# A change to a kernel

A Trainium2 kernel in raw Bass. Each change is traced through the code before it is run; then its result is given, and at the end why.

## The inputs

The reference program's inputs, by name, type and shape:

~~~text
x: float32 [6250, 64]
src: int32 [200000]
dst: int32 [200000]
edge_attr_64: float32 [200000, 64]
L0_gnn_Wl1: float32 [64, 64]
L0_gnn_bl1: float32 [64]
L0_gnn_Wr1: float32 [64, 64]
L0_gnn_br1: float32 [64]
L0_gnn_We1: float32 [64, 64]
L0_gnn_att1: float32 [64]
L0_gnn_bo1: float32 [64]
L0_gnn_Wl2: float32 [64, 64]
L0_gnn_bl2: float32 [64]
L0_gnn_Wr2: float32 [64, 64]
L0_gnn_br2: float32 [64]
L0_gnn_We2: float32 [64, 64]
L0_gnn_att2: float32 [64]
L0_gnn_bo2: float32 [64]
L0_gnn_Wskip: float32 [64, 64]
L0_gnn_bskip: float32 [64]
L1_gnn_eps: float32 []
L1_gnn_W1: float32 [64, 64]
L1_gnn_b1: float32 [64]
L1_gnn_W2: float32 [64, 64]
L1_gnn_b2: float32 [64]
L1_gnn_gamma: float32 [64]
L1_gnn_beta: float32 [64]
L2_gnn_qk_w: float32 [64, 64]
L2_gnn_qk_b: float32 [64]
L2_gnn_v_w: float32 [64, 64]
L2_gnn_v_b: float32 [64]
L2_gnn_o_w: float32 [64, 64]
L2_gnn_o_b: float32 [64]
L2_gnn_ln_g: float32 [64]
L2_gnn_ln_b: float32 [64]
L3_gnn_W1: float32 [64, 128]
L3_gnn_b1: float32 [128]
L3_gnn_W2: float32 [128, 64]
L3_gnn_b2: float32 [64]
~~~

## The kernel

This version passes the check below. Parts that the changes do not touch are left out, as marked.

~~~python
import concourse.bass as bass
from concourse import mybir
from contextlib import ExitStack
import numpy as np
F32 = mybir.dt.float32
BF16 = mybir.dt.bfloat16
I32 = mybir.dt.int32
I16 = mybir.dt.int16
ALU = mybir.AluOpType
ACT = mybir.ActivationFunctionType
AX = mybir.AxisListType
P = 128
N = 6250
D = 64
E = 200000
NT = -(-N // P)
NP = NT * P
GE = 512
GC = GE // P
NG = -(-E // GE)
EP = NG * GE
NGC = -(-NG // P)
# ... lines 23 to 29 stand in the diff
VTAB = VCOLS * P
IDLE = HB - 1
NCH = EP // P
WD = 8
PACK = 1024
SLOTS = 3
SPARE = 2
NW = NP // WD
WT = P // WD
WOVEN = NW // 2 // RING
NWC = -(-NW // P)
NWP = NWC * P
NCC = -(-NCH // P)
CODE = 128
BIAS = 1 << 15
FREE = 16
ROW = D
XR = 3 * D
LOADS = 5
FAR = 1.0e30
CEIL = 1.0e29
EPS = 1.0e-5
class Kit:
    def __init__(self, nc, ctx):
        self.nc, self.ctx = nc, ctx
    def sb(self, name, shape, dt=F32, ctx=None):
        return (ctx or self.ctx).enter_context(self.nc.sbuf_tensor(name, shape, dt))
    def ps(self, name, shape, dt=F32, ctx=None):
        return (ctx or self.ctx).enter_context(self.nc.psum_tensor(name, shape, dt))
    def sem(self, name):
        self.sems.append(self.held.enter_context(self.nc.semaphore(name)))
        return self.sems[-1]
def phase(build_phase):
    def phased(nc, k, *args, **kw):
        k.held, k.sems = ExitStack(), []
        build_phase(nc, k, *args, **kw)
        with nc.Block() as block:
            @block.gpsimd
            def _(pool):
                for sem in k.sems:
                    pool.sem_clear(sem)
# ... lines 71 to 75 left out
def load_nodes(nc, k, x_d, x_sb, ident, identb, iota_node, ones):
    s_x, s_z, s_pool = k.sem("x_loaded"), k.sem("x_zeroed"), k.sem("const_made")
    full = N // P
    with nc.Block() as block:
# ... lines 80 to 90 left out
        def _(pool):
            pool.memset(ident[:], 0.0).then_inc(s_pool, 1)
            pool.wait_ge(s_pool, 1)
            pool.affine_select(out=ident[:], in_=ident[:], compare_op=ALU.not_equal, fill=1.0, base=0,
# ... lines 95 to 107 left out
def layer_norm(nc, k, tag, src, dst, tmp, st, relu_in=False, relu_out=False, add_to=None):
    s_var, s_sd = k.sem(tag + "_var"), k.sem(tag + "_sd")
    mean, var, sd, rs = (st[:, j, :] for j in range(4))
    with nc.Block() as block:
        @block.vector
        def _(dve):
# ... lines 114 to 118 left out
            dve.tensor_scalar(mean[:, 0:NT], mean[:, 0:NT], 1.0 / D, None, ALU.mult)
            dve.drain()
            dve.tensor_tensor(dst[:], src[:], per_node(mean), ALU.subtract)
            dve.drain()
            dve.tensor_tensor(tmp[:], dst[:], dst[:], ALU.mult)
# ... lines 124 to 126 left out
            dve.tensor_scalar(var[:, 0:NT], var[:, 0:NT], 1.0 / D, EPS, ALU.mult, ALU.add).then_inc(s_var, 1)
# ... lines 128 to 130 left out
            dve.tensor_tensor(dst[:], dst[:], per_node(rs), ALU.mult)
# ... lines 132 to 143 left out
def linear(nc, k, tag, h, w_d, width, out, ident):
    s_w, s_one = k.sem(tag + "_w"), k.sem(tag + "_one")
    s_stage, s_tr, s_ht, s_mm = (k.sem(tag + x) for x in ("_staged", "_turned", "_ht", "_mm"))
    s_out = k.sem(tag + "_out")
    with ExitStack() as own:
# ... lines 149 to 151 left out
        turned = k.ps(tag + "_tp", [P, 1024], F32, own)
# ... lines 153 to 158 left out
        def _(dve):
            dve.memset(ht[D:D + 1, :], 1.0).then_inc(s_one, 1)
            with dve.Fori(0, NT // TB) as i:
                dve.tensor_copy(stage[:], h[:, bass.ds(i * TB, TB), :]).then_inc(s_stage, 1)
                dve.wait_ge(s_mm, i + 1)
                dve.tensor_copy(out[:, bass.ds(i * TB, TB), 0:width],
                                made[:, 0:TB * P].rearrange("p (t f) -> p t f", f=P)[:, :, 0:width]).then_inc(s_out, 1)
        @block.tensor
        def _(pe):
            pe.wait_ge(s_w, 16)
            pe.wait_ge(s_one, 1)
            with pe.Fori(0, NT // TB) as i:
                pe.wait_ge(s_stage, i + 1)
                pe.nop(nofuse=True)
                for j in range(TB):
                    last = pe.transpose(turned[0:D, j * P:(j + 1) * P], stage[:, j, :], ident[:])
# ... lines 175 to 181 left out
        def _(act):
            with act.Fori(0, NT // TB) as i:
                act.wait_ge(s_tr, i + 1)
                act.activation(ht[0:D, :], turned[0:D, 0:TB * P], ACT.Copy).then_inc(s_ht, 1)
@phase
def visit_list(nc, k, dstr_d, dst16_d, code_d, turns_sb, scr_d, ident):
    s_in, s_pad, s_16, s_mm, s_rt, s_bc = (k.sem("vl_" + x) for x in ("in", "pad", "i16", "minmax", "round", "bcast"))
    s_code, s_tr, s_c, s_out, s_io = (k.sem("vl_" + x) for x in ("code", "turned", "codei", "stored", "iota"))
    full = NG // P
    with ExitStack() as own:
        sb = lambda n, s, d=F32: k.sb("vl_" + n, s, d, own)
        dst = sb("dst", [P, NGC, GE], I32)
        dst16 = sb("dst16", [P, NGC, GE], I16)
# ... lines 195 to 204 left out
        step = sb("step", [P, NGP])
# ... lines 206 to 217 left out
        def _(sp):
            sp.wait_ge(s_pad, 1)
            rows = dstr_d.rearrange("(g e) -> g e", e=GE)
# ... lines 221 to 223 left out
            rows16 = dst16_d.rearrange("(g e) -> g e", e=GE)
# ... lines 225 to 241 left out
        def _(dve):
# ... lines 243 to 258 left out
            dve.tensor_tensor(whole[:, 1, :], whole[:, 1, :], whole[:, 0, :], ALU.subtract)
            dve.tensor_tensor(fits[:], lohi[:, 1, :], lohi[:, 0, :], ALU.subtract)
            dve.tensor_scalar(whole[:, 0, :], whole[:, 0, :], 2.0, None, ALU.mult)
# ... lines 262 to 266 left out
            dve.tensor_tensor(lohi[:, 0, :], lohi[:, 0, :], fits[:], ALU.mult)
            dve.tensor_tensor(whole[:], whole[:], parted[:].unsqueeze(1).to_broadcast([P, 2, NGC]), ALU.mult)
# ... lines 269 to 278 left out
            dve.tensor_tensor(starts[:], ends[:], table[:, 1, :], ALU.subtract)
            dve.drain()
            dve.scalar_tensor_tensor(base[:], starts[:], 2.0, table[:, 0, :], ALU.mult, ALU.subtract)
            dve.drain()
            dve.tensor_tensor(step[:, 1:NGP], base[:, 1:NGP], base[:, 0:NGP - 1], ALU.subtract)
            dve.tensor_copy(step[:, 0:1], base[:, 0:1])
            dve.tensor_scalar(turns_f[:, 0:1], ends[:, NGP - 1:NGP], float(DRAIN + RING - 1), None, ALU.add)
            dve.tensor_scalar(turns_f[:, 1:2], ends[:, NGP - 1:NGP], float(DRAIN + RING - 1 + P), None, ALU.add)
# ... lines 287 to 289 left out
            dve.tensor_scalar(turns_sb[:], cols_i[:, 0:1], RING.bit_length() - 1, None, ALU.arith_shift_right)
# ... lines 291 to 293 left out
            cols = dve.value_load(cols_i[0:1, 1:2], min_val=1, max_val=VCOLS)
            with dve.Fori(0, cols) as j:
                dve.tensor_scalar(junk[:], ends[:], rank[:, bass.ds(j, 1)], 0.0, ALU.is_le, ALU.add,
                                  accum_out=grp[:, bass.ds(j, 1)])
                dve.drain()
                dve.scalar_tensor_tensor(junk[:], starts[:], rank[:, bass.ds(j, 1)], step[:], ALU.is_le, ALU.mult,
                                         accum_out=off[:, bass.ds(j, 1)])
                dve.drain()
            dve.tensor_scalar(ok[:], rank[:], ends[:, NGP - 1:NGP], None, ALU.is_lt)
            dve.scalar_tensor_tensor(off[:], rank[:], 2.0, off[:], ALU.mult, ALU.subtract)
# ... lines 304 to 306 left out
            dve.scalar_tensor_tensor(grp[:], grp[:], float(CODE), off[:], ALU.mult, ALU.add)
            dve.drain()
            dve.tensor_tensor(grp[:], grp[:], ok[:], ALU.mult)
# ... lines 310 to 321 left out
def split3(dve, src, parts, rest):
    dve.tensor_copy(parts(0), src)
    dve.drain()
    dve.tensor_tensor(rest, src, parts(0), ALU.subtract)
# ... lines 326 to 328 left out
    dve.tensor_tensor(rest, rest, parts(1), ALU.subtract)
# ... lines 330 to 332 left out
class Counting:
    def __init__(self, k, ctx):
        sb = lambda n, s, d=F32: k.sb("adj_" + n, s, d, ctx)
# ... lines 336 to 343 left out
        self.tiles = sb("tiles", [P, 2, NT, WT, WD], BF16)
@phase
def adjacency_plan(nc, k, dstr_d, srcc_d, dstc_d, mm_d, wt_d, plan):
    s_in, s_mm, s_rt, s_bc, s_win, s_wt, s_tab = (k.sem("adj_" + x) for x in
                                                  ("in", "mm", "round", "bcast", "win", "wt", "tab"))
    s_cols, s_iota, s_set = k.sem("adj_cols"), k.sem("adj_iota"), k.sem("adj_set")
# ... lines 350 to 352 left out
    with ExitStack() as prep:
# ... lines 354 to 400 left out
        def _(dve):
# ... lines 402 to 417 left out
            dve.scalar_tensor_tensor(key[:, 0:NCH], key[:, 0:NCH], float(NT), part[:], ALU.mult, ALU.add)
            dve.wait_ge(s_iota, 1)
            dve.tensor_scalar(down[:], up[:], -1.0, BIG + 1.0, ALU.mult, ALU.add)
# ... lines 421 to 423 left out
            for a in range(NWC):
                dve.tensor_scalar(junk[:], ranges[:, 1, 0:NCH], wlo[:, a:a + 1], None, ALU.is_ge)
                dve.drain()
                dve.scalar_tensor_tensor(cond[:], ranges[:, 0, 0:NCH], whi[:, a:a + 1], junk[:], ALU.is_le, ALU.mult)
                dve.drain()
                dve.tensor_tensor_reduce(junk[:], cond[:], down[:], 1.0, 0.0, ALU.mult, ALU.max, accum_out=first[:, a:a + 1])
                dve.drain()
                dve.tensor_tensor_reduce(junk[:], cond[:], up[:], 1.0, 0.0, ALU.mult, ALU.max, accum_out=last[:, a:a + 1])
                dve.drain()
            dve.tensor_scalar(first[:], first[:], -1.0, BIG, ALU.mult, ALU.add)
# ... lines 434 to 439 left out
            dve.tensor_tensor(last[:], last[:], first[:], ALU.subtract)
# ... lines 441 to 447 left out
            dve.scalar_tensor_tensor(first[:], first[:], float(PACK), last[:], ALU.mult, ALU.add)
# ... lines 449 to 452 left out
def gat_tables(nc, k, tag, xlr, rows_d, xr_d):
    s_row, s_xr, s_out = k.sem(tag + "_rows"), k.sem(tag + "_xr"), k.sem(tag + "_rows_out")
# ... lines 455 to 458 left out
        none = k.sb(tag + "_none", [HALF, XR], BF16, own)
        block = own.enter_context(nc.Block())
        @block.vector
        def _(dve):
            dve.memset(none[:], 0.0)
            dve.tensor_copy(rows[:], xlr[:, :, 0:D])
            dve.drain().then_inc(s_row, 1)
            split3(dve, xlr[:, :, D:2 * D], lambda j: xr3[:, :, j, :], rest[:])
            dve.drain().then_inc(s_xr, 1)
        @block.sync
        def _(sp):
            sp.wait_ge(s_row, 1)
            sp.dma_start(rows_d.rearrange("(t p) f -> p t f", p=P), rows[:]).then_inc(s_out, 16)
            sp.dma_start(xr_d[HB:HB + 1, :, :].rearrange("b p f -> (b p) f"), none[:]).then_inc(s_out, 16)
            sp.wait_ge(s_xr, 1)
            for j in range(2):
                sp.dma_start(xr_d[0:HB, :, :].rearrange("(t b) p f -> b p t f", b=2)[j],
                             xr3[HALF * j:HALF * (j + 1), :, :, :].rearrange("p t q f -> p t (q f)")).then_inc(s_out, 16)
            sp.wait_ge(s_out, 64)
@phase
def gat_edges(nc, k, tag, ea_d, src_d, dst16_d, code_d, rows_d, xr_d, we_d, att_d, acc, top, ident,
# ... lines 480 to 487 stand in the diff
    s_used = [k.sem(f"{tag}_used_{x}") for x in ("first", "even", "odd")]
    s_window, s_empty, s_stored = (k.sem(f"{tag}_{x}") for x in ("window", "emptied", "stored"))
    w_first = second * (NW // 2)
    s_set, s_tab, s_w = k.sem(tag + "_set"), k.sem(tag + "_tab"), k.sem(tag + "_wts")
    def count(name, step, visit_delay):
        return step - visit_delay + delay[name] + 1 + FREE
    def window_chunks(eng, regs, w):
        eng.reg_load(regs[1], plan.wtab[0:1, bass.ds(w, 1)])
        eng.reg_alu(regs[0], regs[1], PACK.bit_length() - 1, ALU.logical_shift_right)
        eng.reg_alu(regs[1], regs[1], PACK - 1, ALU.bitwise_and)
        return eng.snap(regs[1], min_val=1, max_val=NCH // 2)
    with ExitStack() as own:
        sb = lambda n, sh, d=F32: k.sb(f"{tag}_{n}", sh, d, own)
        codes = sb("codes", [1, VTAB], I16)
        idx = sb("idx", [P, RING, GC], I32)
# ... lines 503 to 518 stand in the diff
        none = sb("none", [P, WD * NT], BF16)
        att = sb("att", [P, 2, P])
        mps = [k.ps(f"{tag}_mps{j}", [P, 512], F32, own) for j in range(2)]
        sps = [k.ps(f"{tag}_sps{j}", [P, 512], F32, own) for j in range(2)]
        tps = k.ps(f"{tag}_tps", [P, 512], F32, own)
        aps = k.ps(f"{tag}_aps", [P, 512], F32, own)
        counts = [k.ps(f"{tag}_counts{j}", [P, 512], F32, own) for j in range(2)]
        block = own.enter_context(nc.Block())
        @block.sync
        def _(sp):
            sp.dma_start(codes[:], code_d.rearrange("(a b) -> a b", a=1)).then_inc(s_tab, 16)
            sp.dma_start(we[:], we_d).then_inc(s_w, 16)
            sp.dma_start(att[:], att_d).then_inc(s_w, 16)
            sp.wait_ge(s_tab, 16)
            sp.wait_ge(s_set, 3)
            group = sp.alloc_register(tag + "_group")
            pair = sp.alloc_register(tag + "_sp_pair")
            half = [sp.alloc_register(f"{tag}_half{j}") for j in range(2)]
            turns = sp.value_load(turns_sb[0:1, 0:1], min_val=1, max_val=VTAB // RING)
            with sp.Fori(0, turns) as i:
                for u in range(RING):
                    step = i * RING + u
                    if u % 2 == 0:
                        sp.reg_load(pair, words[0:1, bass.ds(i * (RING // 2) + u // 2, 1)])
                    sp.reg_alu(group, pair, CODE.bit_length() - 1 + 16 * (u % 2), ALU.logical_shift_right)
                    sp.reg_add(group, group, BIAS // CODE)
                    sp.reg_alu(group, group, 2 * BIAS // CODE - 1, ALU.bitwise_and)
                    g = sp.snap(group, min_val=0, max_val=NG - 1)
                    sp.reg_alu(half[1], pair, 16 * (u % 2), ALU.logical_shift_right)
                    sp.reg_alu(half[1], half[1], CODE - 1, ALU.bitwise_and)
                    sp.reg_add(half[0], half[1], 1)
                    sp.reg_alu(half[0], half[0], CODE - 2, ALU.bitwise_and)
# ... lines 551 to 557 stand in the diff
                    for j in range(2):
                        sp.dma_start(xr[HALF * j:HALF * (j + 1), u, :],
                                     xr_d[bass.ds(blocks[j], 1), :, :]).then_inc(s_ld[u], 16)
        @block.gpsimd
        def _(pool):
            turns = pool.value_load(turns_sb[0:1, 0:1], min_val=1, max_val=VTAB // RING)
            pool.wait_ge(s_set, 3)
# ... lines 565 to 570 stand in the diff
                                                bass.IndirectOffsetOnAxis(ap=idx[:, u, c:c + 1], axis=0)
                                                ).then_inc(s_g[u], 16)
        @block.vector
        def _(dve):
            dve.memset(rows[:], 1.0)
            dve.memset(hit[:], 0.0)
            dve.memset(none[:], 0.0)
            dve.memset(xr[:], 0.0)
            dve.memset(miss[:], FAR)
            dve.memset(relu[:], 0.0)
            dve.memset(ea[:], 0.0)
            dve.memset(masked[:], FAR)
# ... lines 583 to 593 stand in the diff
            for n in ("masked", "relu", "top", "acc"):
                dve.sem_inc(s[n], FREE)
            dve.wait_ge(s_set, 3)
# ... lines 597 to 603 stand in the diff
            pair_turn, here = dve.alloc_register(tag + "_dve_pairs"), dve.alloc_register(tag + "_dve_chunk")
            span = [here, dve.alloc_register(tag + "_dve_span")]
            dve.reg_mov(pair_turn, 1)
            def hot(slot, w):
                c = dve.snap(here, min_val=0, max_val=NCH + SPARE - 1)
                dve.tensor_scalar(plan.hot_lo[:, slot, :], plan.iota_lo[:], plan.low[:, bass.ds(c, 1)], None, ALU.is_equal)
                dve.tensor_scalar(plan.hot_key[:, slot, :], plan.iota_key[:], plan.winbase[:, bass.ds(w, 1)],
                                  plan.key[:, bass.ds(c, 1)], ALU.add, ALU.is_equal).then_inc(s_hot[slot], 1)
            def count_edges(step):
                w = step + w_first
                pairs = window_chunks(dve, span, w)
                dve.wait_ge(s_used[0], step + 1)
                hot(0, w)
                with dve.Fori(0, pairs):
                    turn = dve.snap(pair_turn, min_val=1, max_val=1 << 24)
                    for b in range(2):
                        dve.reg_add(here, here, 1)
                        dve.wait_ge(s_used[1 + b], turn)
                        hot(1 + b, w)
# ... lines 623 to 676 stand in the diff
            for n in ("fifth", "weight", "evac"):
                act.sem_inc(s[n], FREE)
            act.sem_inc(s_set, 1)
            act.wait_ge(s_set, 3)
            turns = act.value_load(turns_sb[0:1, 0:1], min_val=1, max_val=VTAB // RING)
# ... lines 682 to 701 stand in the diff
                to = plan.tiles[:, bass.ds(slot, 1), :, part, :]
                act.activation(to.rearrange("p a h d -> p (a h) d"),
                               counts[u % 2][:, 0:WD * NT].rearrange("p (d h) -> p h d", h=NT), ACT.Copy).then_inc(s_empty, 1)
            def store(step, turn, to, what):
                act.wait_ge(s_empty, step + 3)
                act.wait_ge(s_stored, turn)
                act.dma_start(to, what).then_inc(s_stored, 16)
            half = NT // 2
            def half_tile(first_step, slot):
                a = WT // 2 * second
                for u in range(RING):
                    visit(first_step + u, u)
                    empty(first_step + u, u, slot, a + u)
                with nc.allow_non_contiguous_dma(reason="half a tile, once"):
                    store(first_step + RING - 1, (half * (1 - second)) * 16 + 16,
                          adj_d[half, :, :].rearrange("p (h w d) -> p h (w d)", w=WT, d=WD)[:, :, a * WD:(a + WT // 2) * WD],
                          plan.tiles[:, slot, :, a:a + WT // 2, :].rearrange("p h w d -> p h (w d)"))
            if second:
                half_tile(0, 1)
            with act.Fori(0, half) as i:
                slot = act.snap(i & 1, min_val=0, max_val=1)
                for u in range(2 * RING):
                    step = i * (2 * RING) + (u + RING * second)
                    visit(step, u)
                    empty(step, u, slot, u)
                store(step, (i + second) * 16 + 16,
                      adj_d[bass.ds(i + (half + 1) * second, 1), :, :].rearrange("a p f -> (a p) f"),
                      plan.tiles[:, bass.ds(slot, 1), :, :, :].rearrange("p a h w d -> p (a h w d)"))
            if not second:
                half_tile(half * 2 * RING, 0)
            with act.Fori(WOVEN, turns) as i:
                for u in range(RING):
                    visit(i * RING + u, u)
            act.wait_ge(s_stored, (half + 1) * 16 + 16)
        @block.tensor
        def _(pe):
            pe.wait_ge(s_w, 32)
            for n in ("message", "score", "turned", "sum"):
                pe.sem_inc(s[n], FREE)
            pe.sem_inc(s_set, 1)
            pe.wait_ge(s_set, 3)
            turns = pe.value_load(turns_sb[0:1, 0:1], min_val=1, max_val=VTAB // RING)
            for sem in s_used:
                pe.sem_inc(sem, 1)
            pair_turn = pe.alloc_register(tag + "_pe_pairs")
            span = [pe.alloc_register(f"{tag}_pe_span{j}") for j in range(2)]
            pe.reg_mov(pair_turn, 1)
            def count_edges(step, bank):
                def add(slot, start):
                    return pe.matmul(bank[:, 0:WD * NT], plan.hot_lo[:, slot, :], plan.hot_key[:, slot, :], start=start,
                                     stop=False)
                pairs = window_chunks(pe, span, step + w_first)
                pe.wait_ge(s_empty, step + 1)
                pe.wait_ge(s_hot[0], step + 1)
                add(0, True).then_inc(s_used[0], 1)
                with pe.Fori(0, pairs):
                    turn = pe.snap(pair_turn, min_val=1, max_val=1 << 24)
                    for b in range(2):
                        pe.wait_ge(s_hot[1 + b], turn)
                        add(1 + b, False).then_inc(s_used[1 + b], 1)
                    pe.reg_add(pair_turn, pair_turn, 1)
                pe.matmul(bank[:, 0:WD * NT], none[:, 0:P], none[:], start=False, stop=True).then_inc(s_window, 1)
# ... lines 764 to 799 stand in the diff
                    last.then_inc(s["sum"], 1)
            with pe.Fori(0, WOVEN) as i:
                turn(i, True)
            with pe.Fori(WOVEN, turns) as i:
                turn(i, False)
@phase
def gat_merge(nc, k, tag, acc, top):
    s_diff, s_exp = k.sem(tag + "_merge_diff"), k.sem(tag + "_merge_exp")
    with ExitStack() as own:
        odd = k.sb(tag + "_odd_top", [P, NT], F32, own)
        both = k.sb(tag + "_both_top", [P, NT], F32, own)
        fall = k.sb(tag + "_merge_fall", [P, 2, NT], F32, own)
        wide = acc[:].rearrange("p (t b) f -> p t b f", b=2)
        tops = top[:].rearrange("p (t b) -> p t b", b=2)
        scale = lambda p, j, a: fall[p, j, a:NT].unsqueeze(2).to_broadcast([p.stop - p.start, NT - a, D + 1])
        low, high, every = slice(0, HALF), slice(HALF, P), slice(0, P)
        block = own.enter_context(nc.Block())
        @block.vector
        def _(dve):
            dve.memset(odd[:], CEIL)
            dve.drain()
# ... lines 821 to 825 left out
            dve.tensor_tensor(fall[:, 0, :], both[:], tops[:, :, 0], ALU.subtract)
            dve.tensor_tensor(fall[:, 1, :], both[:], odd[:], ALU.subtract)
            dve.drain().then_inc(s_diff, 1)
            dve.wait_ge(s_exp, 1)
            dve.tensor_tensor(wide[:, :, 0, :], wide[:, :, 0, :], scale(every, 0, 0), ALU.mult)
            dve.tensor_tensor(wide[low, 0:NT - 1, 1, :], wide[low, 0:NT - 1, 1, :], scale(low, 1, 1), ALU.mult)
            dve.tensor_tensor(wide[high, :, 1, :], wide[high, :, 1, :], scale(high, 1, 0), ALU.mult)
# ... lines 833 to 836 left out
        def _(act):
            act.wait_ge(s_diff, 1)
            act.activation(fall[:], fall[:], ACT.Exp).then_inc(s_exp, 1)
def gat_mean(nc, k, acc, out, bias_sb, st, add=None):
    with nc.Block() as block:
        @block.vector
        def _(dve):
            whole = acc[:].rearrange("p (t b) f -> p t b f", b=2)[:, :, 0, :]
# ... lines 845 to 848 left out
            dve.tensor_tensor(out[:], whole[:, :, 0:D], per_node(st[:, 1, :]), ALU.mult)
# ... lines 850 to 855 left out
def propagate(nc, k, tag, adj_d, parts, out, deg):
    PIECE = 7
    NPC = NT // PIECE
    s_in = [k.sem(f"{tag}_in{j}") for j in range(NPC)]
    s_mm, s_st, s_out, s_use = (k.sem(tag + x) for x in ("_mm", "_staged", "_out", "_used"))
    W = 3 * D + 1
    with ExitStack() as own:
# ... lines 863 to 868 left out
        def _(sp):
            with sp.Fori(0, NT) as t:
                for c in range(NPC):
                    sp.wait_ge(s_use, t * NPC + (c + 1))
                    sp.dma_start(adj[:, c, :], adj_d[bass.ds(t, 1), :, c * PIECE * P:(c + 1) * PIECE * P]).then_inc(s_in[c], 16)
        @block.tensor
        def _(pe):
            pe.sem_inc(s_use, NPC)
# ... lines 877 to 885 left out
            with pe.Fori(0, NT // 2) as i:
# ... lines 887 to 890 left out
        def _(act):
            act.sem_inc(s_st, 2)
            def tile(t, b):
                act.wait_ge(s_use, t * NPC + 2 * NPC)
                act.wait_ge(s_out, t + 1)
                act.activation(stage[:, b, :], banks[b][:, 0:W], ACT.Copy).then_inc(s_st, 1)
            with act.Fori(0, NT // 2) as i:
# ... lines 898 to 901 left out
        def _(dve):
            dve.sem_inc(s_out, 2)
            def tile(t, b):
                dve.wait_ge(s_st, t + 3)
                dve.tensor_tensor(tmp[:, b, :], stage[:, b, D:2 * D], stage[:, b, 2 * D:3 * D], ALU.add)
                if deg is not None:
                    dve.tensor_copy(deg[:, bass.ds(t, 1)], stage[:, b, 3 * D:W])
                dve.drain()
                dve.tensor_tensor(out[:, bass.ds(t, 1), :].rearrange("p a f -> p (a f)"), stage[:, b, 0:D],
                                  tmp[:, b, :], ALU.add).then_inc(s_out, 1)
            with dve.Fori(0, NT // 2) as i:
# ... lines 913 to 915 left out
def to_parts(nc, k, tag, src, parts, scale=None):
    with ExitStack() as own:
# ... lines 918 to 920 left out
        def _(dve):
            if scale is not None:
                dve.tensor_tensor(src[:], src[:], per_node(scale), ALU.mult)
# ... lines 924 to 927 left out
def mlp(nc, k, tag, h, wa_d, hid, wb_d, bias_row, out, ident):
    s_w, s_one, s_stage, s_tr, s_ht, s_m1, s_h2, s_mm = (k.sem(tag + x) for x in (
# ... lines 930 to 933 left out
    with ExitStack() as own:
# ... lines 935 to 939 left out
        turned = k.ps(tag + "_tp", [P, 1024], F32, own)
# ... lines 941 to 948 left out
        def _(dve):
# ... lines 950 to 953 left out
            with dve.Fori(0, NT // TB) as i:
                dve.tensor_copy(stage[:], h[:, bass.ds(i * TB, TB), :]).then_inc(s_stage, 1)
                dve.wait_ge(s_mm, i + 1)
                dve.nop(nofuse=True)
                dve.tensor_copy(out[:, bass.ds(i * TB, TB), 0:D],
# ... lines 959 to 961 left out
        def _(pe):
            pe.wait_ge(s_w, 32)
            pe.wait_ge(s_one, 1)
            with pe.Fori(0, NT // TB) as i:
                pe.wait_ge(s_stage, i + 1)
                pe.nop(nofuse=True)
                for j in range(TB):
                    last = pe.transpose(turned[0:D, j * P:(j + 1) * P], stage[:, j, :], ident[:])
# ... lines 970 to 979 left out
        def _(act):
            with act.Fori(0, NT // TB) as i:
                act.wait_ge(s_tr, i + 1)
                act.activation(ht[0:D, :], turned[0:D, 0:nodes], ACT.Copy).then_inc(s_ht, 1)
# ... lines 984 to 986 left out
def batch_norm(nc, k, z, h, x, ones, gb_d):
    s_g, s_sq, s_mm, s_var, s_sd, s_row, s_bp = (k.sem("bn_" + n) for n in
                                                 ("gb", "sq", "sums", "var", "sd", "row", "bcast"))
    lastp = N - (NT - 1) * P
    with ExitStack() as own:
        sb = lambda n, s: k.sb("bn_" + n, s, F32, own)
# ... lines 993 to 996 left out
        row = sb("row", [1, 2, D])
# ... lines 998 to 1003 left out
        def _(sp):
            sp.dma_start(gb[:], gb_d.rearrange("(o a) b -> o a b", o=1)).then_inc(s_g, 16)
        @block.vector
        def _(dve):
            dve.memset(sums[:], 0.0)
            dve.tensor_tensor(sq[:], z[:], z[:], ALU.mult)
# ... lines 1010 to 1015 left out
            dve.tensor_scalar(bc[:, 0, :], tot[:, 0:D], 1.0 / N, None, ALU.mult)
            dve.drain()
            dve.tensor_tensor(z[:], z[:], wide(bc[:, 0, :]), ALU.subtract)
            dve.drain()
            dve.tensor_tensor(sq[:], z[:], z[:], ALU.mult)
# ... lines 1021 to 1026 left out
            dve.tensor_scalar(st[:, 0, :], tot[0:1, 64:64 + D], 1.0 / N, EPS, ALU.mult, ALU.add).then_inc(s_var, 1)
            dve.wait_ge(s_sd, 1)
            dve.reciprocal(st[:, 2, :], st[:, 1, :])
            dve.wait_ge(s_g, 16)
            dve.drain()
            dve.tensor_tensor(row[:, 0, :], st[:, 2, :], gb[:, 0, :], ALU.mult)
# ... lines 1033 to 1037 left out
            dve.tensor_tensor(z[:], z[:], wide(bc[:, 0, :]), ALU.mult)
# ... lines 1039 to 1056 left out
def attention(nc, k, adj_d, qkv, out, identb):
# ... lines 1058 to 1065 left out
    s_set, s_tr, s_qt = k.sem("at_set"), k.sem("at_turned"), k.sem("at_qt")
    s_in = [k.sem(f"at_in{j}") for j in range(2)]
    s_q, s_s, s_e, s_w, s_sum, s_out = (k.sem("at_" + n) for n in ("query", "score", "exp", "weight", "sum", "out"))
    with ExitStack() as own:
# ... lines 1070 to 1072 left out
        with ExitStack() as prep:
            split = k.sb("at_split", [P, NT, 3, D], BF16, prep)
            stage = k.sb("at_stage", [P, 5, P], BF16, prep)
            turned = k.ps("at_turned", [P, 5, P], BF16, prep)
            block = prep.enter_context(nc.Block())
            @block.vector
            def _(dve):
# ... lines 1080 to 1085 left out
                with dve.Fori(0, NT) as t:
                    dve.tensor_copy(halves[:, 0:3, :], split[:, bass.ds(t, 1), :, :].rearrange("p t c f -> p (t c) f"))
# ... lines 1088 to 1093 left out
                    dve.nop(nofuse=True)
                    dve.tensor_copy(src[:, :, bass.ds(t, 1), :].rearrange("p a t n -> p a (t n)"), turned[:, 0:2, :])
                    dve.tensor_copy(ask[:, bass.ds(t, 1), :, :].rearrange("p t c n -> p (t c) n"), turned[:, 2:5, :])
                    dve.drain()
            @block.tensor
            def _(pe):
                with pe.Fori(0, NT) as t:
                    pe.wait_ge(s_set, t + 1)
                    pe.nop(nofuse=True)
                    for j in range(5):
                        last = pe.transpose(turned[:, j, :], stage[:, j, :], identb[:])
# ... lines 1105 to 1110 left out
        sps = [k.ps(f"at_s{j}", [P, 512], F32, own) for j in range(4)]
# ... lines 1112 to 1114 left out
        def _(sp):
            def tile(t, n, b):
                sp.wait_ge(s_out, t + 1)
                sp.dma_start(adj[:, b, :], adj_d[bass.ds(t, 1), :, :].rearrange("a p f -> (a p) f")).then_inc(s_in[b], 16)
            with sp.Fori(0, NT // 2) as i:
# ... lines 1120 to 1123 left out
        def _(pe):
            pe.sem_inc(s_sum, FREE)
            def tile(t, b):
# ... lines 1127 to 1135 left out
                for j, (a, z) in enumerate(quads):
                    pe.wait_ge(s_e, t * NQD + (back(j) + 1 + FREE))
                    for c in range(a, z):
                        to = sps[j % 4][:, (c - a) * P:(c - a + 1) * P]
# ... lines 1140 to 1147 left out
            with pe.Fori(0, NT // 2) as i:
# ... lines 1149 to 1152 left out
        def _(act):
            act.sem_inc(s_e, FREE)
            def tile(t, b):
                for j, (a, z) in enumerate(quads):
                    act.wait_ge(s_s, t * NQD + (j + 1))
                    act.wait_ge(s_w, t * NQD + (back(j) + 1 + FREE))
                    act.activation(ex[:, j % 4, 0:(z - a) * P], sps[j % 4][:, 0:(z - a) * P], ACT.Exp,
                                   scale=1.0 / 8.0).then_inc(s_e, 1)
            with act.Fori(0, NT // 2) as i:
# ... lines 1162 to 1165 left out
        def _(dve):
            dve.sem_inc(s_w, FREE)
            dve.sem_inc(s_out, 2)
            dve.tensor_copy(query[:, 0, :, :], ask[:, 0, :, :]).then_inc(s_q, 1)
            def tile(t, n, b, more):
                if more:
                    dve.tensor_copy(query[:, 1 - b, :, :], ask[:, bass.ds(t + 1, 1), :, :].rearrange("p a c n -> p (a c) n")).then_inc(s_q, 1)
                dve.wait_ge(s_in[b], n * 16 + 16)
                for j, (a, z) in enumerate(quads):
# ... lines 1175 to 1180 left out
                    dve.tensor_tensor(wt[:, j % 4, 0:w], e, adj[:, b, a * P:z * P], ALU.mult).then_inc(s_w, 1)
# ... lines 1182 to 1186 left out
                dve.tensor_scalar(out[:, bass.ds(t, 1), :].rearrange("p a f -> p (a f)"), ops[b][:, 0:D], den[:, 1:2],
                                  None, ALU.mult).then_inc(s_out, 1)
            with dve.Fori(0, NT // 2) as i:
# ... lines 1190 to 1192 left out
def add_wide(nc, k, x, y, scale=None, shift=None, relu=False):
    with nc.Block() as block:
        @block.vector
        def _(dve):
            if scale is not None:
                dve.tensor_tensor(y[:], y[:], scale[:].unsqueeze(1).to_broadcast([P, NT, D]), ALU.mult)
# ... lines 1199 to 1202 left out
def gin_input(nc, k, z, h, eps_sb):
    with nc.Block() as block:
        @block.vector
        def _(dve):
            dve.tensor_scalar(eps_sb[:], eps_sb[:], 1.0, None, ALU.add)
            dve.drain()
            dve.scalar_tensor_tensor(z[:], h[:], eps_sb[:, 0:1], z[:], ALU.mult, ALU.add)
@phase
def degree_scale(nc, k, deg, dinv):
    s_d, s_r = k.sem("deg_plus"), k.sem("deg_root")
# ... lines 1213 to 1222 left out
def gcn_output(nc, k, z, y, dinv, bias=None, x=None):
    with nc.Block() as block:
        @block.vector
        def _(dve):
            dve.tensor_tensor(z[:], z[:], y[:], ALU.add)
            dve.drain()
            dve.tensor_tensor(z[:], z[:], per_node(dinv), ALU.mult)
            if bias is not None:
                dve.drain()
                dve.tensor_tensor(z[:], z[:], bias[:].unsqueeze(1).to_broadcast([P, NT, D]), ALU.add)
# ... lines 1233 to 1235 left out
def build(nc, ins, out_d, stage):
    ctx = ExitStack()
    with ctx:
# ... lines 1239 to 1248 left out
        node = lambda n, c, w=D, d=F32: k.sb(n, [P, NT, w], d, c)
        x = node("x_sb", ctx)
        h = node("h_sb", ctx)
# ... lines 1252 to 1255 left out
        turns = k.sb("turns", [P, 1], I32)
# ... lines 1257 to 1261 left out
        visit_list(nc, k, ins["dst_row"], dst16_d, code_d, turns, scr_d, ident)
        def norm(tag, src, dst, **kw):
            with ExitStack() as own:
                layer_norm(nc, k, tag, src, dst, node(tag + "_tmp", own), stats, **kw)
        norm("ln0", x, h, relu_out=True)
        with ExitStack() as lay:
            plan = Counting(k, lay)
            adjacency_plan(nc, k, ins["dst_row"], ins["src_c"], ins["dst_c"], mm_d, wt_d, plan)
            g = node("g_sb", lay)
            for n in (1, 2):
                tag = f"gat{n}"
                with ExitStack() as edges:
                    with ExitStack() as own:
                        xlr = node(tag + "_xlr", own, 2 * D)
                        linear(nc, k, tag + "_lin", h if n == 1 else g, ins[f"wlr{n}"], 2 * D, xlr, ident)
                        gat_tables(nc, k, tag + "_tab", xlr, rows_d, xr_d)
                    acc = k.sb(tag + "_acc", [P, HB, D + 1], F32, edges)
                    top = k.sb(tag + "_top", [P, HB], F32, edges)
                    gat_edges(nc, k, tag, ins["ea"], ins["src_g"], dst16_d.rearrange("(g e) -> g e", e=GE), code_d,
                              rows_d, xr_d, ins[f"we{n}"], ins[f"att{n}"], acc, top, ident, iota_node, turns, plan, adj_d, n - 1)
                    gat_merge(nc, k, tag, acc, top)
                    if n == 1:
                        gat_mean(nc, k, acc, g, vec["bo1"], stats)
                    else:
                        with ExitStack() as own:
                            skip = node("skip", own)
                            linear(nc, k, "skip", h, ins["wskip"], D, skip, ident)
                            gat_mean(nc, k, acc, g, vec["bo2"], stats, skip)
# ... lines 1290 to 1298 left out
        parts = node("parts", ctx, 3 * D + 1, BF16)
        z = node("z_sb", ctx)
# ... lines 1301 to 1310 left out
        with ExitStack() as own:
            qkv = node("qkv", own, 2 * D)
# ... lines 1313 to 1322 left out
        to_parts(nc, k, "gcn1", h, parts, scale=dinv)
# ... lines 1324 to 1326 left out
        to_parts(nc, k, "gcn2", h, parts, scale=dinv)
# ... lines 1328 to 1336 left out
def load_vectors(nc, k, ins, vec, eps_sb):
    s = k.sem("vectors_in")
# ... lines 1339 to 1346 left out
def store_nodes(nc, k, x, out_d):
    s = k.sem("stored")
# ... lines 1349 to 1355 left out
def lay_out(i):
# ... lines 1357 to 1362 left out
    o["src_g"] = src.reshape(NG, GC, P).transpose(0, 2, 1)
    o["src_c"] = src.reshape(EP // P, P).T
    o["dst_c"] = dst.reshape(EP // P, P).T
    o["ea"] = ea.reshape(NG, 2, GE // 2, D).transpose(0, 1, 3, 2).reshape(NG, P, GE // 2)
# ... lines 1367 to 1404 left out
~~~

## The check

Each version is built for the chip and then run in the instruction-level simulator with its race detector on. The run must end, and the outputs must be finite and agree with the reference within bounds. A version can fail by a data race, a semaphore race, a deadlock, NaN or inf, wrong values, a read of memory that it has not written, or a refusal by the build. The simulator fills memory that was never written with NaN and refuses most reads of bytes that still belong to an earlier tile.

## Change 1, to the kernel above

~~~diff
--- before.py
+++ after.py
@@ -23,7 +23,8 @@
 NGP = NGC * P
 TB = 7
 RING = 8
-DRAIN = 5
+DRAIN = 4
+TURN = 4
 HB = 2 * NT
 HALF = P // 2
 VCOLS = -(-(NG * NT + 2 * RING + DRAIN) // P)
@@ -480,8 +481,9 @@
               iota_node, turns_sb, plan, adj_d, second):
     names = ("masked", "message", "fifth", "relu", "score", "top", "weight", "turned", "evac", "sum", "acc")
     s = {n: k.sem(f"{tag}_{n}") for n in names}
-    delay = {"masked": 0, "message": 1, "fifth": 1, "relu": 1, "score": 2, "top": 2, "weight": 2, "turned": 3,
-             "evac": 3, "sum": 4, "acc": 5}
+    delay = {"masked": 0, "message": 0, "fifth": 0, "relu": 1, "score": 1, "top": 2, "weight": 2, "turned": 2, "evac": 2,
+             "sum": 3, "acc": 4}
+    s_loaded = k.sem(tag + "_loaded")
     s_ld = [k.sem(f"{tag}_in{j}") for j in range(RING)]
     s_g = [k.ctx.enter_context(nc.semaphore(f"{tag}_rows{j}")) for j in range(RING)]
     s_hot = [k.sem(f"{tag}_hot_{x}") for x in ("first", "even", "odd")]
@@ -503,16 +505,15 @@
         rows = sb("rows", [P, RING, GC, D + 1])
         dstb = sb("dstb", [P, RING, GE], I16)
         ea = sb("ea", [P, RING, GE // 2])
-        hit = sb("hit", [P, 2, GE], BF16)
+        hit = sb("hit", [P, 4, GE], BF16)
         miss = sb("miss", [P, 4, GE], BF16)
         xr = sb("xr", [P, RING, XR], BF16)
         relu = sb("relu", [P, 2, GE // 2])
         masked = sb("masked", [P, 2, GE])
         wts = sb("weights", [P, 2, GE])
         wtsT = sb("weightsT", [P, 2, GE])
-        gmax = sb("gmax", [P, 2])
         newtop = sb("newtop", [P, 2])
-        fall = sb("fall", [P, 2])
+        oldtop = sb("oldtop", [P, 4])
         shrink = sb("shrink", [P, 4])
         words = codes[:].bitcast(I32)
         we = sb("we", [P, P])
@@ -551,7 +552,7 @@
                     sp.reg_alu(half[1], half[1], CODE - 2, ALU.bitwise_and)
                     sp.reg_add(half[1], half[1], 1)
                     blocks = [sp.snap(half[0], min_val=0, max_val=HB), sp.snap(half[1], min_val=1, max_val=HB - 1)]
-                    sp.wait_ge(s["sum"], count("sum", step, RING))
+                    sp.wait_ge(s["message"], count("message", step, RING))
                     sp.dma_start(idx[:, u, :], src_d[bass.ds(g, 1), :, :]).then_inc(s_ld[u], 16)
                     sp.dma_start(dstb[:, u, :], dst16_d[bass.ds(g, 1), :].to_broadcast([P, GE])).then_inc(s_ld[u], 16)
                     sp.dma_start(ea[:, u, :], ea_d[bass.ds(g, 1), :, :]).then_inc(s_ld[u], 16)
@@ -565,6 +566,8 @@
             with pool.Fori(0, turns) as i:
                 for u in range(RING):
                     pool.wait_ge(s_ld[u], i * (16 * LOADS) + 16 * LOADS)
+                    pool.sem_inc(s_loaded, 1)
+                    pool.wait_ge(s["sum"], count("sum", i * RING + u, RING))
                     pool.nop(nofuse=True)
                     for c in range(GC):
                         pool.indirect_dma_start(rows[:, u, c, 0:ROW], None, rows_d,
@@ -583,11 +586,13 @@
             dve.memset(wts[:], 0.0)
             dve.memset(wtsT[:], 0.0)
             dve.memset(newtop[:], 0.0)
-            dve.memset(fall[:], 0.0)
+            dve.memset(oldtop[:], 0.0)
             dve.memset(shrink[:], 0.0)
             dve.memset(acc[:], 0.0)
             dve.memset(top[:], CEIL)
             dve.memset(aps[:, 0:D + 1], 0.0)
+            dve.memset(mps[1][:, 0:GE // 2], 0.0)
+            dve.memset(sps[0][:], 0.0)
             dve.wait_ge(s_w, 32)
             dve.tensor_scalar(att[:], att[:], -1.0, None, ALU.mult)
             dve.drain().then_inc(s_set, 1)
@@ -597,7 +602,7 @@
             dve.wait_ge(s_tab, 16)
             turns = dve.value_load(turns_sb[0:1, 0:1], min_val=1, max_val=VTAB // RING)
             carry = [dve.alloc_register(f"{tag}_t{j}") for j in range(DRAIN)]
-            fresh = [dve.alloc_register(f"{tag}_f{j}") for j in range(RING)]
+            fresh = [dve.alloc_register(f"{tag}_f{j}") for j in range(TURN)]
             pair = dve.alloc_register(tag + "_dve_pair")
             for r in carry:
                 dve.reg_mov(r, IDLE)
@@ -623,54 +628,49 @@
                     dve.reg_add(pair_turn, pair_turn, 1)
             def turn(i, woven):
                 tiles = [dve.snap(r, min_val=0, max_val=IDLE) for r in carry]
-                for u in range(RING):
-                    step = i * RING + u
+                for u in range(TURN):
+                    step = i * TURN + u
                     if u % 2 == 0:
-                        dve.reg_load(pair, words[0:1, bass.ds(i * (RING // 2) + u // 2, 1)])
+                        dve.reg_load(pair, words[0:1, bass.ds(i * (TURN // 2) + u // 2, 1)])
                     else:
                         dve.reg_alu(pair, pair, 16, ALU.logical_shift_right)
                     dve.reg_alu(fresh[u], pair, CODE - 1, ALU.bitwise_and)
                     tiles.append(dve.snap(fresh[u], min_val=0, max_val=IDLE))
                     t = tiles[-1]
-                    tm, ta = tiles[-3], tiles[-6]
+                    tm, ta = tiles[-3], tiles[-5]
                     node = iota_node[:, bass.ds(t, 1)]
-                    dve.wait_ge(s_ld[u], i * (16 * LOADS) + 16 * LOADS)
-                    dve.wait_ge(s_g[u], i * (16 * GC) + 16 * GC)
-                    dve.wait_ge(s["message"], count("message", step, 2))
-                    dve.wait_ge(s["score"], count("score", step, 4))
+                    near = dstb[:, bass.ds((i & 1) * TURN + u, 1), :].rearrange("p a e -> p (a e)")
+                    dve.drain()
+                    dve.tensor_copy(oldtop[:, (u - 2) % 4:(u - 2) % 4 + 1], top[:, bass.ds(tm, 1)])
+                    dve.wait_ge(s_loaded, step + 1)
+                    dve.wait_ge(s["message"], count("message", step, 4))
                     dve.nop(nofuse=True)
-                    dve.tensor_scalar(hit[:, u % 2, :], dstb[:, u, :], node, None, ALU.is_equal)
-                    dve.tensor_scalar(miss[:, u % 4, :], dstb[:, u, :], node, FAR, ALU.not_equal, ALU.mult
+                    dve.tensor_scalar(hit[:, u % 4, :], near, node, None, ALU.is_equal)
+                    dve.tensor_scalar(miss[:, u % 4, :], near, node, FAR, ALU.not_equal, ALU.mult
                                       ).then_inc(s["masked"], 1)
-                    dve.wait_ge(s["sum"], count("sum", step, 5))
-                    a = acc[:, bass.ds(ta, 1), :].rearrange("p a f -> p (a f)")
-                    dve.scalar_tensor_tensor(a, a, shrink[:, (u - 5) % 4:(u - 5) % 4 + 1],
-                                             aps[:, 0:D + 1], ALU.mult, ALU.add).then_inc(s["acc"], 1)
-                    if woven:
-                        count_edges(step)
-                    dve.wait_ge(s["message"], count("message", step, 1))
                     dve.wait_ge(s["fifth"], count("fifth", step, 1))
-                    dve.nop(nofuse=True)
                     j = (u - 1) % 2
                     dve.tensor_tensor(relu[:, j, :], mps[j][:, 0:GE // 2], relu[:, j, :], ALU.max).then_inc(s["relu"], 1)
+                    dve.drain()
                     dve.wait_ge(s["score"], count("score", step, 2))
                     dve.wait_ge(s["weight"], count("weight", step, 4))
                     dve.nop(nofuse=True)
-                    j = (u - 2) % 2
-                    dve.tensor_tensor_reduce(masked[:, j, :], sps[j][:], miss[:, (u - 2) % 4, :], 1.0, CEIL,
-                                             ALU.add, ALU.min, accum_out=gmax[:, j:j + 1])
-                    dve.drain()
-                    dve.tensor_tensor(newtop[:, j:j + 1], top[:, bass.ds(tm, 1)], gmax[:, j:j + 1], ALU.min)
-                    dve.drain()
-                    dve.tensor_tensor(fall[:, j:j + 1], newtop[:, j:j + 1], top[:, bass.ds(tm, 1)], ALU.subtract
-                                      ).then_inc(s["top"], 1)
+                    j, o = (u - 2) % 2, (u - 2) % 4
+                    dve.tensor_tensor_reduce(masked[:, j, :], sps[j][:], miss[:, o, :], 1.0, oldtop[:, o:o + 1],
+                                             ALU.add, ALU.min, accum_out=newtop[:, j:j + 1]).then_inc(s["top"], 1)
+                    dve.wait_ge(s["sum"], count("sum", step, 4))
+                    a = acc[:, bass.ds(ta, 1), :].rearrange("p a f -> p (a f)")
+                    dve.scalar_tensor_tensor(a, a, shrink[:, u % 4:u % 4 + 1],
+                                             aps[:, 0:D + 1], ALU.mult, ALU.add).then_inc(s["acc"], 1)
                     dve.drain()
                     dve.tensor_copy(top[:, bass.ds(tm, 1)], newtop[:, j:j + 1])
+                    if woven:
+                        count_edges(step)
                 for r, t in zip(carry, tiles[-DRAIN:]):
                     dve.reg_mov(r, t)
-            with dve.Fori(0, WOVEN) as i:
+            with dve.Fori(0, WOVEN * RING // TURN) as i:
                 turn(i, True)
-            with dve.Fori(WOVEN, turns) as i:
+            with dve.Fori(WOVEN * RING // TURN, dve.snap(turns * (RING // TURN), min_val=1)) as i:
                 turn(i, False)
         @block.scalar
         def _(act):
@@ -682,20 +682,21 @@
             act.sem_inc(s_empty, 2)
             act.sem_inc(s_stored, 16)
             def visit(step, u):
-                j = (u - 1) % 2
-                act.wait_ge(s["message"], count("message", step, 1))
-                act.wait_ge(s["score"], count("score", step, 3))
-                act.activation(relu[:, j, :], mps[j][:, 0:GE // 2], ACT.Copy, scale=0.2).then_inc(s["fifth"], 1)
                 j = (u - 2) % 2
                 act.wait_ge(s["top"], count("top", step, 2))
                 act.wait_ge(s["turned"], count("turned", step, 4))
                 act.activation(wts[:, j, :], masked[:, j, :], ACT.Exp, bias=newtop[:, j:j + 1], scale=-1.0)
                 act.wait_ge(s["acc"], count("acc", step, 6))
-                act.activation(shrink[:, (u - 2) % 4:(u - 2) % 4 + 1], fall[:, j:j + 1], ACT.Exp)
+                act.activation(shrink[:, (u - 2) % 4:(u - 2) % 4 + 1], oldtop[:, (u - 2) % 4:(u - 2) % 4 + 1], ACT.Exp,
+                               bias=newtop[:, j:j + 1], scale=-1.0)
                 act.drain().then_inc(s["weight"], 1)
-                j = (u - 3) % 2
-                act.wait_ge(s["turned"], count("turned", step, 3))
-                act.wait_ge(s["sum"], count("sum", step, 5))
+                j = u % 2
+                act.wait_ge(s["message"], count("message", step, 0))
+                act.wait_ge(s["score"], count("score", step, 2))
+                act.activation(relu[:, j, :], mps[j][:, 0:GE // 2], ACT.Copy, scale=0.2).then_inc(s["fifth"], 1)
+                j = (u - 2) % 2
+                act.wait_ge(s["turned"], count("turned", step, 2))
+                act.wait_ge(s["sum"], count("sum", step, 4))
                 act.activation(wtsT[:, j, :], tps[:], ACT.Copy).then_inc(s["evac"], 1)
             def empty(step, u, slot, part):
                 act.wait_ge(s_window, step + 1)
@@ -764,36 +765,38 @@
             def turn(i, woven):
                 for u in range(RING):
                     step = i * RING + u
-                    v, j = (u - 1) % RING, (u - 1) % 2
-                    pe.wait_ge(s["masked"], count("masked", step, 1))
-                    pe.wait_ge(s["relu"], count("relu", step, 3))
+                    v, j = u, u % 2
+                    pe.wait_ge(s["masked"], count("masked", step, 0))
+                    pe.wait_ge(s["relu"], count("relu", step, 2))
+                    pe.wait_ge(s_g[v], i * (16 * GC) + 16 * GC)
+                    pe.nop(nofuse=True)
                     pe.matmul(mps[j][:, 0:GE // 2], we[:], ea[:, v, :], start=True, stop=False)
                     for q in range(3):
                         for h in range(2):
                             pe.matmul(mps[j][64 * h:64 * h + 64, 0:GE // 2], xr[:, v, q * D:(q + 1) * D],
-                                      hit[:, j, h * (GE // 2):(h + 1) * (GE // 2)], start=False, stop=False)
+                                      hit[:, u % 4, h * (GE // 2):(h + 1) * (GE // 2)], start=False, stop=False)
                     for c in (0, 2, 1, 3):
                         last = pe.matmul(mps[j][64 * (c // 2):64 * (c // 2) + 64, P * (c % 2):P * (c % 2) + P],
                                          rows[:, v, c, 0:D], ident[:], start=False, stop=(c % 2 == 1))
                     last.then_inc(s["message"], 1)
-                    j = (u - 2) % 2
-                    pe.wait_ge(s["relu"], count("relu", step, 2))
-                    pe.wait_ge(s["top"], count("top", step, 4))
+                    j = (u - 1) % 2
+                    pe.wait_ge(s["relu"], count("relu", step, 1))
+                    pe.wait_ge(s["top"], count("top", step, 3))
                     for h in range(2):
                         last = pe.matmul(sps[j][:, h * (GE // 2):(h + 1) * (GE // 2)], att[:, h, :], relu[:, j, :],
                                          start=True, stop=True)
                     last.then_inc(s["score"], 1)
                     if woven:
                         count_edges(step, counts[u % 2])
-                    j = (u - 3) % 2
-                    pe.wait_ge(s["weight"], count("weight", step, 3))
-                    pe.wait_ge(s["evac"], count("evac", step, 4))
+                    j = (u - 2) % 2
+                    pe.wait_ge(s["weight"], count("weight", step, 2))
+                    pe.wait_ge(s["evac"], count("evac", step, 3))
                     for c in range(GC):
                         last = pe.transpose(tps[:, c * P:(c + 1) * P], wts[:, j, c * P:(c + 1) * P], ident[:])
                     last.then_inc(s["turned"], 1)
-                    j, v = (u - 4) % 2, (u - 4) % RING
-                    pe.wait_ge(s["evac"], count("evac", step, 4))
-                    pe.wait_ge(s["acc"], count("acc", step, 5))
+                    j, v = (u - 3) % 2, (u - 3) % RING
+                    pe.wait_ge(s["evac"], count("evac", step, 3))
+                    pe.wait_ge(s["acc"], count("acc", step, 4))
                     for c in range(GC):
                         last = pe.matmul(aps[:, 0:D + 1], wtsT[:, j, c * P:(c + 1) * P], rows[:, v, c, 0:D + 1],
                                          start=(c == 0), stop=(c == GC - 1))
~~~

### Trace

1. The diff, in order.
 - Constants: `DRAIN` 5→4, new `TURN = 4`; `VCOLS` depends on `DRAIN`.
 - `delay` is rewritten; semaphore `s_loaded` is new.
 - `hit` grows to 4 slots; `gmax` and `fall` go, `oldtop` [P,4] comes.
 - SP waits on `message` instead of `sum`.
 - Pool increments `s_loaded`, then waits on `sum` before the gathers.
 - DVE gains memsets of `oldtop`, `mps[1]`, `sps[0]`; `fresh` has TURN registers.
 - The DVE turn covers 4 steps, is reordered, drops the `s_ld`/`s_g` waits, and its reduce starts from `oldtop`.
 - ACT is reordered; `shrink` comes from `oldtop` and `newtop`.
 - PE moves each stage one visit earlier and waits on `s_g`.

2. Constants. NG = 391, so `VCOLS` = ceil((19159+16+4)/128) = 150; with 5 it was also 150. With V visits, turns = floor((V+11)/8), so steps ≥ V+4. The last visit V-1 reaches `acc` at step V+3, inside the run.

3. Delays against code. At step s: masked(s), message(s), fifth(s), relu(s-1), score(s-1), top(s-2), weight(s-2), turned(s-2), evac(s-2), sum(s-3), acc(s-4). Each equals its `delay` entry, and all eleven names get their `FREE` increment, so `count` names the intended visit.

4. Does dropping the `s_ld` wait on DVE expose `dstb`? Pool runs `pool.wait_ge(s_ld[u], ...)`, then `pool.sem_inc(s_loaded, 1)`; DVE runs `dve.wait_ge(s_loaded, step + 1)`. The slot `(i & 1) * TURN + u` gives 0..3 for i=0, 4..7 for i=1, 0 for i=2: step mod 8. The load is ordered before the read. `xr` and `ea` reach PE through the Pool wait, the gather and `pe.wait_ge(s_g[v], i * 64 + 64)`.

5. Does SP refill too early? At step 8 it waits message ≥ 8-8+0+17 = 17, which is message(0) done. That matmul group had waited on masked(0), increment on the `miss` write that follows `hit`, so `dstb` slot 0 has been read; `s_g` shows the gather finished with `idx`; `ea` and `xr` are read only by message. `rows` is also read by sum, and the gather has its own wait: at step 5 sum ≥ 5-8+3+17 = 17, exactly PE step 0, whose sum uses v=(0-3)%8=5. Closed, including for the dummy visit. Increments of `s_ld[u]` for the next turn likewise come only after Pool passed its wait.

6. First trip. DVE step 0 reads `mps[1]`, memset to zero; fifth ≥ 16 holds. It then reads `sps[0]`, also memset, with `miss` slot 2 at FAR. newtop = min(CEIL, 1e30) = CEIL. ACT computes exp(1e29-1e30)=0 and shrink exp(-1e29+1e29)=1. The acc of visit -4 uses shrink slot 0 = 0 and zeroed `aps`. PE sum at step 0 multiplies zeroed `wtsT` with `rows` slot 5 = 1. All finite. At step 1 `sps[1]` came from PE step 0 with `relu[1]` = 0. The memsets precede the DVE drain that increments `s_set`, and PE waits for 3.

7. PSUM banks. Message(s) writes mps[s%2] after relu(s-2); ACT reads it after message(s), DVE after fifth(s): serial. Score(s-1) writes sps[(s-1)%2] after top(s-3); DVE meanwhile reads the other bank. `tps`: turned(s-2) follows evac(s-3), and evac follows turned. `aps`: sum(s-3) follows acc(s-4), which follows sum(s-4). No bank has two engines at once.

8. SBUF reuse. `hit[s%4]` is rewritten after message(s-4). `relu[s%2]` by ACT after score(s-2). `wts` after turned(s-4); `wtsT` after sum(s-4). `shrink[(s-2)%4]` after acc(s-6); its DVE read `u % 4` is (s-4)%4 and follows sum(s-4), after evac(s-4), which comes later on ACT than weight(s-4). `masked` and `newtop` are rewritten after weight(s-4).

9. Could `oldtop[(s-2)%4]` be overwritten while ACT reads visit s-6? The write precedes step s's own weight wait. Step s-1 had waited weight(s-5), and ACT completes s-6 before that behind its drain. This was the least obvious hazard, and the previous step's wait covers it.

10. DVE chains. The Trainium skill's VectorE page warns that a per-partition scalar written by the preceding op is read stale. `top` is written at the end of a step, and the next begins with `dve.drain()` before copying to `oldtop`. Between that copy and the reduce stand several ops and the drain after relu. newtop→top has a drain between, as does acc→next acc. Two visits to the same tile therefore see updated `top` and `acc`.

11. Values. Scores are negated, so newtop = min(oldtop, min masked), as before with CEIL redundant because `top` ≤ CEIL. shrink = exp(newtop-oldtop), identical to exp(fall). `tm` = tiles[-3] is visit s-2; `ta` = tiles[-5] is s-4; at u=0 the list has 5 entries, so index 0. The last four tiles are carried.

12. Deadlock? Within step s: DVE masked→PE message→ACT fifth→DVE relu at s+1. DVE relu(s-1) needs only ACT step s-1; top needs PE step s-1; acc needs sum(s-4) from PE step s-1. ACT weight needs DVE top of s, and PE turned follows it. DVE `count_edges` now stands last, and PE's stands after score; everything PE needs before it comes from DVE earlier in step s, from ACT step s-1 or, through `s_g`, from Pool's gathers. PE then releases DVE through `s_used`. `s_empty` ≥ step+1 needs ACT through s-2. No cycle appears.

13. Trip counts: WOVEN = 49; DVE runs 98×4 = 392 woven steps, PE 49×8 = 392. The tail runs from 98 to 2·turns, matching. Codes index `i*2 + u//2` covers the same words. ACT starts on multiples of 8, so mod 4 and parity hold.

14. Operands. `tensor_tensor_reduce` takes an fp32 [P,1] pointer as initial value; the skill does not say whether this op permits it, though pointer scalars are ordinary on VectorE. One PSUM input remains. `snap(turns * 2, min_val=1)` has no stated maximum, and the `i & 1` slice relies on inferred range. SBUF growth is 2048 bytes per partition, small; the total cannot be formed.

15. Forecast: no fault is found. The riskiest new access is the early `oldtop` write, closed by step s-1's `weight` wait; early refill is closed by `message` and Pool's `sum` wait. What remains is acceptance of the new reduce operand and register range by the build.

Verdict before the run: it passes the check (chance of passing: 82 in 100).

### Result

The version passed the check. It also gave the right result on a Trainium2 chip.

## Why change 1 passed

A near version failed with a data race:

~~~text
RaceCondition: Single-core race (core 0)
READ(gat1_oldtop) without proper synchronization with prior op WRITE(gat1_oldtop) which is DVE instruction #166, but this READ is only synchronized with DVE instructions through #165.
Prior Instruction I-1313 : DVE TensorCopy out=[dt.float32@gat1_oldtop_set+2:[[4, 128], [1, 1]]] in=[dt.float32@gat1_top_set:R[DVE_tmp_1316][[98, 128], [1, 1]]] 
[cut]
~~~

From that version to this one:

~~~diff
--- before.py
+++ after.py
@@ -652,4 +652,5 @@
                     j = (u - 1) % 2
                     dve.tensor_tensor(relu[:, j, :], mps[j][:, 0:GE // 2], relu[:, j, :], ALU.max).then_inc(s["relu"], 1)
+                    dve.drain()
                     dve.wait_ge(s["score"], count("score", step, 2))
                     dve.wait_ge(s["weight"], count("weight", step, 4))
~~~

The change makes `oldtop[:, o:o + 1]` the starting value of `dve.tensor_tensor_reduce`. The same engine writes that column earlier in the same step, with `dve.tensor_copy(oldtop[:, (u - 2) % 4:(u - 2) % 4 + 1], top[:, bass.ds(tm, 1)])`. The `dve.drain()` at the head of the step stands before the copy and cannot cover it. The waits in between, on `s_loaded`, `message`, `fifth`, `score` and `weight`, concern earlier visits or other engines. None of them shows the copy finished. Only the `dve.drain()` after the `relu` write does.

The near version differs by that one line. Its message names the DVE TensorCopy into `gat1_oldtop` at offset +2, which is (0 - 2) % 4 at u = 0. It says a later READ is synchronized only through #165, while the write is #166. The reader is not printed; it is likely the reduce, since ACT reads `oldtop` only after `s["top"]`.

The rule comes from the message: program order on DVE does not count as completion. The Trainium skill's VectorE page agrees that a same-engine read-after-write is not safe without synchronization, yet says one intervening DVE op removed the stale read. Three ops intervene here, so harm from the near version on a chip is doubtful and not run.

The trace in hindsight. The forecast was right. Step 10 decided it: it names the copy into `oldtop`, the reduce that reads it, and "the drain after relu" between them, which is the line the near version lacks. It also credits "several ops", which order nothing for the checker. Step 15 ranks the `oldtop` overwrite (step 9) as riskiest, while the near run shows the read after the copy. Recounted: 150 columns, 17 for both refill waits, 392 woven steps, 2048 bytes of growth. The result settles step 14's open doubts: the build took the pointer as the reduce's initial value, and the `dve.snap` without a maximum. No step's verdict rested on left-out lines.

To carry over. When a change turns a constant scalar operand into a column written earlier in the same step by the same Vector queue, look for a drain, or a wait that shows the write finished, between that write and the read; a drain before the write, waits that do not show it finished and intervening ops do not satisfy the race detector.
